# A change to a kernel

A Trainium2 kernel in Tile. Each change is traced through the code before it is run; then its result is given, and at the end why.

## The inputs

From the reference program:

~~~python
kernel_name = 'mk_adj_resnorm_d2_adj_512_b98d68'
def setup_inputs(seed: int = 0):
    np.random.seed(seed)
    _w = jnp.asarray
    def _rec_inputs():
        import jax
        import jax.numpy as jnp
        _gk = jax.random.key(seed)
        x = -0.0002928 + 1 * jax.random.normal(jax.random.fold_in(_gk, 1), (32, 512, 512), jnp.float32)
        _a = jax.random.bernoulli(jax.random.fold_in(_gk, 2), 0.0625, (512, 512))
        _a = jnp.logical_or(_a, jnp.swapaxes(_a, -1, -2))
        _a = jnp.logical_or(_a, jnp.eye(512, dtype=bool))
        _af = _a.astype(jnp.float32)
        adj = _af
        return x, adj
    x, adj = _rec_inputs()
    def _L0_gnn_setup():
        import jax, jax.numpy as jnp
        import numpy as np
        B, N, D = (4, 2048, 512)
        H, HD = (8, 64)
        key = jax.random.key(seed)
        ks = jax.random.split(key, 6)
        x = jax.random.normal(ks[0], (B, N, D), dtype=jnp.float32)
        adj = (jax.random.uniform(ks[1], (N, N)) < 0.1).astype(jnp.float32)
        adj = jnp.maximum(adj, jnp.eye(N, dtype=jnp.float32))
        s = 0.02
        Wq = jax.random.normal(ks[2], (D, H * HD), dtype=jnp.float32) * s
        Wk = jax.random.normal(ks[3], (D, H * HD), dtype=jnp.float32) * s
        Wv = jax.random.normal(ks[4], (D, H * HD), dtype=jnp.float32) * s
        bq = jnp.zeros((H * HD,), dtype=jnp.float32)
        bk = jnp.zeros((H * HD,), dtype=jnp.float32)
        bv = jnp.zeros((H * HD,), dtype=jnp.float32)
        return {'x': x, 'adj': adj, 'Wq': Wq, 'bq': bq, 'Wk': Wk, 'bk': bk, 'Wv': Wv, 'bv': bv}
    _L0_gnn_all = _L0_gnn_setup()
    _L0_gnn_in = {k: v for k, v in _L0_gnn_all.items() if k in ('Wq', 'bq', 'Wk', 'bk', 'Wv', 'bv', )}
    del _L0_gnn_all
    def _L1_gnn_setup():
        import jax, jax.numpy as jnp
        import numpy as np
        B, N, D, O = (8, 4096, 512, 512)
        key = jax.random.key(seed)
        k1, k2, k3, k4 = jax.random.split(key, 4)
        x = jax.random.normal(k1, (B, N, D), dtype=jnp.float32)
        adj = jax.random.uniform(k2, (N, N), dtype=jnp.float32)
        weight = jax.random.normal(k3, (D, O), dtype=jnp.float32) * 0.02
        bias = jax.random.normal(k4, (O,), dtype=jnp.float32) * 0.02
        return {'x': x, 'adj': adj, 'weight': weight, 'bias': bias}
    _L1_gnn_all = _L1_gnn_setup()
    _L1_gnn_in = {k: v for k, v in _L1_gnn_all.items() if k in ('weight', 'bias', )}
    del _L1_gnn_all
    return {
        "x": x,
        "adj": adj,
        "L0_gnn_Wq": _L0_gnn_in["Wq"],
        "L0_gnn_bq": _L0_gnn_in["bq"],
        "L0_gnn_Wk": _L0_gnn_in["Wk"],
        "L0_gnn_bk": _L0_gnn_in["bk"],
        "L0_gnn_Wv": _L0_gnn_in["Wv"],
        "L0_gnn_bv": _L0_gnn_in["bv"],
        "L1_gnn_weight": _L1_gnn_in["weight"],
        "L1_gnn_bias": _L1_gnn_in["bias"],
    }
~~~

## The kernel

This version passes the check below. Parts that the changes do not touch are left out, as marked.

~~~python
from contextlib import ExitStack
import concourse.bass as bass
import concourse.tile as tile
from concourse import mybir
from concourse.masks import make_identity
from concourse._compat import with_exitstack
FP = mybir.dt.float32
FR = mybir.dt.float32r
I32 = mybir.dt.int32
U8 = mybir.dt.uint8
AF = mybir.ActivationFunctionType
ALU = mybir.AluOpType
AX = mybir.AxisListType
EPS = 1e-5
# ... lines 15 to 25 stand in the diff
BOUND = 1.0e20
def load_row(nc, pool, v, name):
    t = pool.tile([P, v.shape[0]], FP, name=name)
    nc.sync.dma_start(t, bass.AP(tensor=v.tensor, offset=v.offset, ap=[[0, P], [1, v.shape[0]]]))
    return t
def load_col(nc, pool, v, name):
    t = pool.tile([P, v.shape[0] // P], FP, name=name)
    nc.sync.dma_start(t, v.rearrange("(c p) -> p c", p=P))
    return t
def load_weight(pool, w, name, queue):
    t = pool.tile([P, w.shape[0] // P, w.shape[1]], FP, name=name)
# ... lines 37 to 39 left out
def general_kernel(ctx: ExitStack, tc, x, adj, Wq, bq, Wk, bk, Wv, bv, W1, b1, out):
    nc = tc.nc
    B, N, D = x.shape
    H = Wq.shape[1] // HD
    NB, DB = N // P, D // P
    root = float(HD) ** 0.5
    consts = ctx.enter_context(tc.tile_pool(name="g_consts", bufs=1))
    work = ctx.enter_context(tc.tile_pool(name="g_work", bufs=1))
    psum = ctx.enter_context(tc.tile_pool(name="g_psum", bufs=1, space=bass.MemoryType.PSUM))
    ident = consts.tile([P, P], FP, name="g_ident")
# ... lines 50 to 52 left out
    wq = load_weight(consts, Wq, "g_wq", nc.scalar)
    wk = load_weight(consts, Wk, "g_wk", nc.sync)
    wv = load_weight(consts, Wv, "g_wv", nc.scalar)
    w1 = load_weight(consts, W1, "g_w1", nc.scalar)
    bq_c = load_col(nc, consts, bq, "g_bq")
    bk_c = load_col(nc, consts, bk, "g_bk")
    bv_r = load_row(nc, consts, bv, "g_bv")
    b1_r = load_row(nc, consts, b1, "g_b1")
    adj_s = consts.tile([P, NB, N], FP, name="g_adj")
# ... lines 62 to 64 left out
    def transpose(dst, src):
        for c in range(NB):
            pt = psum.tile([P, NB, P], FP, name="g_pt")
            for m in range(NB):
                nc.tensor.transpose(pt[:, m, :], src[:, c, m * P:(m + 1) * P], ident)
            nc.vector.tensor_copy(dst[:, :, c * P:(c + 1) * P], pt)
    def product(dst, left, right, bias=None, col=None):
# ... lines 72 to 94 left out
    adjT = consts.tile([P, NB, N], FP, name="g_adjT")
    transpose(adjT, adj_s)
    with tc.For_i(0, B, 1) as b:
# ... lines 98 to 104 left out
        product(q, wq, flip, col=bq_c)
        product(k, wk, flip, col=bk_c)
        product(v, flip, wv, bias=bv_r)
# ... lines 108 to 139 left out
        product(z, y, w1)
        nc.vector.tensor_add(rows, rows, z)
        norm(rows)
        nc.sync.dma_start(out[bass.ds(b, 1)].rearrange("o (c p) d -> p (o c) d", p=P), rows)
def gnn_resnorm_kernel(tc, *args):
    nc = tc.nc
    with tc.tile_pool(name="verdict", bufs=1) as keep:
        verdict = keep.tile([1, 1], I32, name="verdict")
        fast_kernel(tc, verdict, *args)
        amiss = nc.values_load(verdict[0:1, 0:1], min_val=0, max_val=1,
# ... lines 150 to 155 stand in the diff
    B, N, D = x.shape
    H = Wq.shape[1] // HD
# ... lines 158 to 164 stand in the diff
    psum = ctx.enter_context(tc.tile_pool(name="psum", bufs=1, space=bass.MemoryType.PSUM))
    passing = ctx.enter_context(tc.tile_pool(name="passing", bufs=2, space=bass.MemoryType.DRAM))
# ... lines 167 to 181 stand in the diff
            place_squares(IN[b, d], x[b], d)
    def place_squares(t, rows, d):
# ... lines 184 to 209 stand in the diff
    nc.gpsimd.memset(ones, 1.0)
    eps = consts.tile([P, 1], FP, name="eps")
    nc.gpsimd.memset(eps, EPS)
    zero = consts.tile([P, 1], FP, name="zero")
    nc.gpsimd.memset(zero, 0.0)
    watched = consts.tile([P, 2, NB, GROUP], FP, name="watched")
    nc.gpsimd.memset(watched, 0.0)
    adjT = consts.tile([P, NB, N], FR, name="adjT")
    inexact = consts.tile([P, NB], FP, name="inexact")
    gap = consts.tile([P, NB, N], U8, name="gap")
    def adjacency(c):
        turned = work.tile([P, N], FP, name="attT")
        nc.vector.transpose(turned, adj_s[:, c, :, :].rearrange("p j f -> p (j f)"))
# ... lines 223 to 319 stand in the diff
            RSTD[b + which] = work.tile([P, 2 * NB], FP, name="rstd", bufs=3)
            SHIFT[b + which] = work.tile([P, 2 * NB], FP, name="shift", bufs=3)
        st = work.tile([P, nc.vector.BN_STATS_DIM], FP, name="bnst")
        nc.vector.bn_stats(st, X[b][:, c, :])
        nc.vector.bn_aggr(STAT[b + which][:, which * NB + c, :], st)
    def square_root(t, slots):
        nc.scalar.activation(RSTD[t][:, slots], STAT[t][:, slots, 1], AF.Sqrt, bias=eps)
    def invert_root(t, slots):
        rstd = RSTD[t][:, slots]
        nc.vector.reciprocal(rstd, rstd)
        nc.vector.scalar_tensor_tensor(SHIFT[t][:, slots], STAT[t][:, slots, 0], -1.0, rstd,
                                       op0=ALU.mult, op1=ALU.mult)
    def normalise(t, slot):
# ... lines 333 to 433 stand in the diff
        later = []
        for hp in range(g * PAIRS, (g + 1) * PAIRS):
            for j in range(NB):
                e = E[b, hp, j] = work.tile([P, 2, N], FP, name="e", bufs=8)
# ... lines 438 to 444 stand in the diff
                                                   op0=ALU.mult, op1=ALU.add)
                nc.scalar.activation(e, e, AF.Exp, scale=1.0 / root)
            added = [(add_exponentials, b, hp, j) for j in range(1, NB)]
            if hp % PAIRS:
                later = added
            else:
                run(added)
        return later
    def add_exponentials(b, hp, j):
        if j == 1:
            ES[b, hp] = work.tile([P, 2, N], FP, name="es", bufs=PAIRS)
        nc.gpsimd.tensor_add(ES[b, hp], ES[b, hp] if j > 1 else E[b, hp, 0], E[b, hp, j])
    def attend(b, hp):
        po = bank(N)
# ... lines 459 to 471 stand in the diff
        at = AT[b, hp] = work.tile([P, N], FP, name="attT")
        if (b, hp // PAIRS) == (B - 1, HP // PAIRS - 1):
            nc.scalar.activation(at, po, AF.Copy)
            return
        nc.vector.transpose(at, po)
        TURNED[b, hp] = passing.tile([P, N], FP, name="turned")
        nc.sync.dma_start(TURNED[b, hp], at)
    def fetch_rows(b, hp):
        rows = ROWS[b, hp] = work.tile([P, NB, P], FP, name="rows")
        turned = TURNED.pop((b, hp)).rearrange("(i r) (c j f) -> j r c i f", r=SQ, c=NB, f=SQ)
        for j in range(P // SQ):
            nc.sync.dma_start(rows[j * SQ:(j + 1) * SQ, :, :].rearrange("p c (i f) -> p c i f", f=SQ), turned[j])
    def fold_squares(b, hp):
# ... lines 485 to 498 stand in the diff
            nc.sync.dma_start(PASSED[b, hp // PAIRS], part.rearrange("p i c h -> p i (c h)"))
    def fetch_parts(b, g):
        part = PART[b, g].rearrange("p a c h -> p a (c h)")
        passed = PASSED.pop((b, g)).rearrange("(a r) i x -> i r a x", r=SQ)
        for i in range(P // SQ):
            nc.sync.dma_start(part[i * SQ:(i + 1) * SQ, :, :], passed[i])
    def add_up(b, g):
        both = work.tile([P, 2, NB, GROUP], FP, name="inverse")
        total, inverse = both[:, 0, :, :], both[:, 1, :, :]
        nc.vector.tensor_reduce(total, PART.pop((b, g)).rearrange("p a c h -> p c h a"), axis=AX.X, op=ALU.add)
        nc.vector.reciprocal(inverse, total)
        nc.gpsimd.tensor_add(watched, watched, both)
        INVERSE[b, g] = inverse
    def inverse_of(b, hp):
        first = 2 * hp % GROUP
# ... lines 514 to 521 left out
        cols = X[b][:, :, hp * P:(hp + 1) * P]
        nc.gpsimd.tensor_add(cols, cols, ROWS.pop((b, hp)))
    def last_residual(b, hp):
        pt = bank(NB, 2, HD)
# ... lines 526 to 528 left out
        cols = X[b][:, :, hp * P:(hp + 1) * P]
        nc.vector.tensor_add(cols, pt.rearrange("p c s d -> p c (s d)"), cols)
    def judge():
        seen = consts.tile([P, 3], FP, name="seen")
        nc.vector.tensor_reduce(seen[:, 0:2], watched.rearrange("p k c h -> p k (c h)"), axis=AX.X, op=ALU.add)
        nc.vector.tensor_reduce(seen[:, 2:3], inexact, axis=AX.X, op=ALU.add)
        well = consts.tile([P, 4], FP, name="well")
        nc.vector.tensor_scalar(well[:, 0:2], seen[:, 0:2], BOUND, None, op0=ALU.is_le)
        nc.vector.tensor_scalar(well[:, 2:3], seen[:, 2:3], 0.0, None, op0=ALU.is_equal)
        nc.vector.tensor_reduce(well[:, 3:4], well[:, 0:3], axis=AX.X, op=ALU.min)
        return well[:, 3:4]
    def run(units):
        for unit in units:
            unit[0](*unit[1:])
    still = work.tile([P, N], FP, name="attT")[:, 0:P]
    nc.vector.memset(still, 0.0)
# ... lines 545 to 597 stand in the diff
        lo, hi = which * NB, (which + 1) * NB
        return [(square_root, t, slice(lo, hi)), (invert_root, t, slice(lo, hi))] + [
# ... lines 600 to 607 stand in the diff
        merged = []
# ... lines 609 to 756 stand in the diff
    import numpy as np
    import concourse.bacc as bacc
    from concourse.bass_utils import run_bass_kernel_spmd
    nc = bacc.Bacc("TRN2", target_bir_lowering=False, num_devices=1)
    arrays, args = {}, []
    for name in _INS:
        a = np.ascontiguousarray(inputs[name])
        arrays[f"in_{name}_dram"] = a
        args.append(nc.dram_tensor(f"in_{name}_dram", a.shape, mybir.dt.from_np(a.dtype), kind="ExternalInput").ap())
    shape = arrays["in_x_dram"].shape
# ... lines 767 to 771 left out
~~~

## The check

Each version is built for the chip and then run in the instruction-level simulator with its race detector on. The run must end, and the outputs must be finite and agree with the reference within bounds. A version can fail by a data race, a semaphore race, a deadlock, NaN or inf, wrong values, a read of memory that it has not written, or a refusal by the build. The simulator fills memory that was never written with NaN and refuses most reads of bytes that still belong to an earlier tile. Tile gives a tile its slot at its first write; tiles of one tag take their slots in the order in which the code first writes them, while other ready work may be reordered; a deadlock over slots is found when the kernel is built.

## Change 1, to the kernel above

~~~diff
--- before.py
+++ after.py
@@ -15,11 +15,8 @@
 NEG = -1.0e9
 P = 128
 HD = 64
-FACTORS = {1: ("A11", "B11"), 2: ("A12", "B21"), 3: ("S4", "B22"), 4: ("A22", "T4"),
-           5: ("S1", "T1"), 6: ("S2", "T2"), 7: ("S3", "T3")}
-ORDER = (1, 5, 6, 7, 2, 3, 4)
-A_AT = {"A11": 0, "A12": 1, "A21": 2, "S3": 2, "A22": 3, "S1": 4, "S2": 5, "S4": 6}
-B_AT = {"B11": 0, "B21": 1, "B12": 2, "T3": 2, "B22": 3, "T1": 4, "T2": 5, "T4": 6}
+EPSILON = 2.0 ** -12
+SHRINK = 1.0 - 2.0 ** -13
 SQ = 32
 XIN = 4
 GROUP = 4
@@ -150,6 +147,7 @@
                                skip_runtime_bounds_check_because="it is a comparison's result, 0 or 1")
         with tc.If(amiss > 0):
             general_kernel(tc, *args)
+HIGH, REST, BOTH = 0, 1, 2
 @with_exitstack
 def fast_kernel(ctx: ExitStack, tc, verdict, x, adj, Wq, bq, Wk, bk, Wv, bv, W1, b1, out):
     nc = tc.nc
@@ -158,7 +156,7 @@
     HP = H // 2
     NB = N // P
     DB = D // P
-    assert N == 512 and D == 512 and H * HD == D and B > 2
+    assert N == 512 and D == 512 and H * HD == D and B > 3
     root = float(HD) ** 0.5
     consts = ctx.enter_context(tc.tile_pool(name="consts", bufs=1))
     work = ctx.enter_context(tc.tile_pool(name="work", bufs=2))
@@ -167,15 +165,19 @@
     ctx.enter_context(tc.manual_schedule())
     def bank(*shape):
         return psum.tile([P, *shape], FP, name="bank", tag="bank", bufs=8)
+    def plain(t):
+        return t.bitcast(FP)
     X, IN = {}, {}
-    half = N // 2
+    def rows_tile(b):
+        if b == B - 1:
+            return work.tile([P, NB, D], FP, name="xlast", tag="wv", bufs=1)
+        return work.tile([P, NB, D], FP, name="xs", bufs=2)
     def load(b):
-        X[b] = work.tile([P, NB, D], FP, name="xT" if b == B - 1 > 1 else "xs", bufs=1 if b == B - 1 > 1 else 2)
+        X[b] = rows_tile(b)
         nc.sync.dma_start(X[b], x[b].rearrange("(c p) d -> p c d", p=P))
-    def load_block(b, c, cols=slice(0, D)):
-        if (b, c) not in IN:
-            IN[b, c] = work.tile([P, D], FP, name="xin", bufs=XIN)
-        nc.sync.dma_start(IN[b, c][:, cols], x[b, c * P:(c + 1) * P, cols])
+    def load_block(b, c):
+        IN[b, c] = work.tile([P, D], FP, name="xin", bufs=XIN)
+        nc.sync.dma_start(IN[b, c], x[b, c * P:(c + 1) * P, :])
     def load_squares(b):
         for d in range(DB):
             IN[b, d] = work.tile([P, N // SQ, SQ], FP, name="xin", bufs=XIN)
@@ -184,26 +186,26 @@
         for i in range(P // SQ):
             cols = rows[:, d * P + i * SQ:d * P + (i + 1) * SQ]
             nc.sync.dma_start(t[i * SQ:(i + 1) * SQ, :, :], cols.rearrange("(j r) f -> r j f", r=SQ))
-    def load_factors(w, name, t=None):
-        if t is None:
-            t = consts.tile([P, 7, 2, half], FP, name=name)
-        for s in range(2):
-            nc.sync.dma_start(t[:, 2 * s:2 * s + 2, :, :].rearrange("p a c f -> p (a c) f"),
-                              w[:, s * half:(s + 1) * half].rearrange("(c p) f -> p c f", p=P))
-        return t
-    wq = consts.tile([P, 7, 2, half], FP, name="wq")
-    def load_factor(name, r, c):
-        nc.sync.dma_start(wq[:, B_AT[name], :, :], Wq[r * half:(r + 1) * half, c * half:(c + 1) * half].rearrange(
-            "(c p) f -> p c f", p=P))
-    for c in range(2):
-        load_block(0, c, slice(0, half))
-    load_factor("B11", 0, 0)
-    for c in range(2):
-        load_block(0, c, slice(half, D))
-    for c in (2, 3):
+    RAW = {}
+    def load_raw(which, w, m):
+        if m % 2 == 0:
+            RAW[which, m // 2] = work.tile([P, 2, DB, P], FP, name="e", bufs=8)
+        nc.sync.dma_start(RAW[which, m // 2][:, m % 2, :, :],
+                          w[:, m * P:(m + 1) * P].rearrange("(c p) f -> p c f", p=P))
+    def load_halves(which, w, name, bufs):
+        for i in range(2):
+            RAW[which, i] = work.tile([P, 2, D], FP, name=name, bufs=bufs)
+            nc.sync.dma_start(RAW[which, i], w[2 * i * P:2 * (i + 1) * P, :].rearrange("(c p) f -> p c f", p=P))
+    load_block(0, 0)
+    load_raw("q", Wq, 0)
+    for c in range(1, NB):
         load_block(0, c)
-    for name, r, c in (("B21", 1, 0), ("B12", 0, 1), ("B22", 1, 1)):
-        load_factor(name, r, c)
+    load_raw("k", Wk, 0)
+    bq_c = load_col(nc, consts, bq, "bq_c")
+    bk_c = load_col(nc, consts, bk, "bk_c")
+    for m in range(1, DB):
+        load_raw("q", Wq, m)
+        load_raw("k", Wk, m)
     ident = consts.tile([P, P], FP, name="ident")
     make_identity(nc, ident)
     ones = consts.tile([P, 1], FP, name="ones")
@@ -223,97 +225,102 @@
         nc.scalar.activation(adjT[:, c, :], turned, AF.Copy)
         nc.vector.tensor_scalar(gap[:, c, :], turned, 0.0, None, op0=ALU.is_equal)
     def look_for_low_half(c):
-        kept = work.tile([P, N], FR, name="high")
+        kept = work.tile([P, N], FR, name="kept", tag="turn")
         squares = adj_s[:, c, :, :].rearrange("p j f -> p (j f)")
         nc.scalar.activation(kept, squares, AF.Copy)
         cut = work.tile([P, N], FP, name="attT")
-        nc.vector.tensor_tensor(cut, squares, kept.bitcast(FP), op=ALU.not_equal)
+        nc.vector.tensor_tensor(cut, squares, plain(kept), op=ALU.not_equal)
         nc.vector.tensor_reduce(inexact[:, c:c + 1], cut, axis=AX.X, op=ALU.add)
     XT, QT, KT, V = {}, {}, {}, {}
-    def sum_weights(w, n):
-        b11, b21, b12, b22, t1, t2, t4 = (w[:, i, :, :] for i in range(7))
-        nc.vector.tensor_sub(*((t1, b12, b11), (b12, b22, b12), (t2, b22, t1), (t4, b21, t2))[n])
-    def combine(w, bias, which=range(4)):
-        for n in which:
-            sum_weights(w, n)
-        width = bias.shape[1] // 2
-        nc.vector.tensor_sub(bias[:, width:], bias[:, width:], bias[:, :width])
-    def combine_rows(t, engine=nc.gpsimd, which=range(3)):
-        a11, a12, a21, _, s1, s2, s4 = (t[:, i, :, :] for i in range(7))
-        for n in which:
-            engine.tensor_sub(*((s2, s1, a11), (a21, a11, a21), (s4, a12, s2))[n])
-    def x_transpose(b, c, sides=(0, 1)):
-        if b not in XT:
-            XT[b] = work.tile([P, 7, 2, half], FP, name="xT", bufs=1)
-        xt = XT[b]
-        pt = bank(2, 2, P)
-        for d in (2 * s + k for s in sides for k in range(2)):
-            nc.tensor.transpose(pt[:, d // 2, d % 2, :], IN[b, c][:, d * P:(d + 1) * P], ident)
-        below, cols, lo, hi = c // 2, slice(c % 2 * P, (c % 2 + 1) * P), sides[0], sides[-1] + 1
-        nc.scalar.activation(xt[:, 2 * below + lo:2 * below + hi, :, cols], pt[:, lo:hi, :, :], AF.Copy)
-        if below:
-            nc.vector.tensor_add(xt[:, A_AT["S1"], :, cols], pt[:, 1, :, :], xt[:, A_AT["A21"], :, cols])
+    def split_high(high, a):
+        nc.scalar.activation(high, a, AF.Copy, scale=EPSILON * SHRINK)
+    def split_rest(rest, high, a):
+        nc.vector.scalar_tensor_tensor(rest, plain(high), -1.0 / EPSILON, a, op0=ALU.mult, op1=ALU.add)
+    def split_both(both, high, rest, engine=nc.gpsimd):
+        engine.tensor_sub(both, plain(high), plain(rest))
+    def split_weight(high, rest, both, w, temp):
+        nc.scalar.activation(high, w, AF.Copy, scale=SHRINK / EPSILON)
+        nc.scalar.activation(temp, w, AF.Copy, scale=SHRINK)
+        nc.vector.scalar_tensor_tensor(rest, w, 1.0 / EPSILON, plain(high), op0=ALU.mult, op1=ALU.subtract)
+        nc.gpsimd.tensor_sub(both, plain(rest), plain(temp))
+    def factors(name="factors"):
+        return work.tile([P, 3, DB, N], FR, name=name, tag="factors", bufs=1)
+    def x_transpose(c):
+        if c == 0:
+            XT[0] = factors()
+        pt = bank(DB, P)
+        for d in range(DB):
+            nc.tensor.transpose(pt[:, d, :], IN[0, c][:, d * P:(d + 1) * P], ident)
+        high, rest, both = (XT[0][:, f, :, c * P:(c + 1) * P] for f in range(3))
+        split_high(high, pt)
+        split_rest(rest, high, pt)
+        split_both(both, high, rest)
+    TURN = {}
     def turn_squares(b, d):
+        TURN[b, d] = work.tile([P, N], FP, name="turn", bufs=2)
+        nc.vector.transpose(TURN[b, d], IN[b, d].rearrange("p j f -> p (j f)"))
+    def split_x(b, d):
         if d == 0:
-            XT[b] = work.tile([P, 7, 2, half], FP, name="xT", bufs=1)
-        xt = XT[b]
-        nc.vector.transpose(xt[:, d // 2:d // 2 + 3:2, d % 2, :],
-                            IN[b, d].rearrange("p j f -> p (j f)").rearrange("p (a n) -> p a n", a=2))
-    def sum_rows(b):
-        xt = XT[b]
-        nc.gpsimd.tensor_add(xt[:, A_AT["S1"], :, :], xt[:, A_AT["A21"], :, :], xt[:, A_AT["A22"], :, :])
-        combine_rows(xt)
-    def block_product(pm, t, w, i, turned=False, parts=(0, 1)):
-        left, right = FACTORS[i]
-        left, right = t[:, A_AT[left], :, :], w[:, B_AT[right], :, :]
-        if turned:
-            left, right = right, left
-        for r in parts:
-            for d in range(2):
-                nc.tensor.matmul(pm[:, r, :], left[:, d, r * P:(r + 1) * P], right[:, d, :],
-                                 start=(d == 0), stop=(d == 1))
-    def project(b, which, i, pm=None):
-        w, bias, store = {"q": (wq, bq_c, QT), "k": (wk, bk_c, KT), "v": (wv, bv_r, V)}[which]
-        values = which == "v"
-        if i == 1:
-            store[b] = [work.tile([P, NB, half] if values else [P, 2, N], FP, name=which, bufs=3 if values else 2) for _ in range(2)]
-        if values:
-            c11, c12 = (t[:, 0:2, :] for t in store[b])
-            c21, c22 = (t[:, 2:4, :] for t in store[b])
-        else:
-            c11, c12 = (t[:, :, 0:half] for t in store[b])
-            c21, c22 = (t[:, :, half:] for t in store[b])
-        if pm is None:
-            pm = bank(2, half)
-            block_product(pm, XT[b], w, i, turned=not values)
-        add = nc.vector.tensor_add
-        if i in (1, 5):
-            out_, s = (c11, 0) if i == 1 else (c22, 1)
-            if values:
-                add(out_, pm, bias[:, None, s * half:(s + 1) * half].to_broadcast([P, 2, half]))
-            else:
-                for r in range(2):
-                    nc.scalar.activation(out_[:, r, :], pm[:, r, :], AF.Identity,
-                                         bias=bias[:, 2 * s + r:2 * s + r + 1])
-        elif i == 6:
-            add(c12, pm, c11)
-        elif i == 7:
-            add(c21, pm, c12)
-            nc.gpsimd.tensor_add(c12, c12, c22)
-            nc.gpsimd.tensor_add(c22, c22, c21)
-        else:
-            into = {2: c11, 3: c12, 4: c21}[i]
-            add(into, pm, into)
+            XT[b] = factors()
+        high, rest, both = (XT[b][:, f, d, :] for f in range(3))
+        a = TURN.pop((b, d))
+        split_high(high, a)
+        split_rest(rest, high, a)
+        split_both(both, high, rest)
     def flips(b):
-        return [(turn_squares, b, d) for d in range(DB)] + [(sum_rows, b)] if b < B else []
-    def projections(b):
         if b >= B:
             return []
-        units = [(project, b, which, i) for which in "qkv" for i in ORDER]
-        for n in (5, 12):
-            units[n:n + 4] = units[n + 2:n + 4] + units[n:n + 2]
-        return units
-    STAT, RSTD, SHIFT, HIGH, LOW = {}, {}, {}, {}, {}
+        return [(turn_squares, b, 0), (turn_squares, b, 1), (split_x, b, 0), (turn_squares, b, 2), (split_x, b, 1),
+                (turn_squares, b, 3), (split_x, b, 2), (split_x, b, 3)]
+    SEQUENCE = [(which, m) for m in range(DB) for which in "qk"]
+    CHUNK, KEPT = {}, {}
+    AHEAD = 3
+    def chunks():
+        return [work.tile([P, DB, P], FR, name="stream", bufs=3 * AHEAD) for _ in range(3)]
+    def make_chunk(which, m):
+        CHUNK[0, which, m] = made = chunks()
+        w = RAW[which, m // 2][:, m % 2, :, :]
+        split_weight(*made, w, work.tile([P, DB, P], FR, name="temp", tag="turn"))
+        for f, part in enumerate(made):
+            KEPT[which, m, f] = passing.tile([P, DB, P], FP, name=f"kept_{which}{m}{f}", bufs=1)
+            nc.sync.dma_start(KEPT[which, m, f], plain(part))
+    def fetch_chunk(n):
+        b, (which, m) = n // len(SEQUENCE), SEQUENCE[n % len(SEQUENCE)]
+        if b >= B:
+            return
+        CHUNK[b, which, m] = chunks()
+        for f, part in enumerate(CHUNK[b, which, m]):
+            nc.sync.dma_start(plain(part), KEPT[which, m, f])
+    def three_passes(near, far, left, right):
+        for f, pm in ((HIGH, near), (REST, near), (BOTH, far)):
+            for d in range(DB):
+                nc.tensor.matmul(pm, left(f, d), right(f, d), start=(f != REST and d == 0),
+                                 stop=(f != HIGH and d == DB - 1))
+    def project(b, which, m):
+        bias, store = {"q": (bq_c, QT), "k": (bk_c, KT)}[which]
+        n = b * len(SEQUENCE) + SEQUENCE.index((which, m))
+        if b == 0 and n + AHEAD < len(SEQUENCE):
+            make_chunk(*SEQUENCE[n + AHEAD])
+        near, far = bank(N), bank(N)
+        w, xt = CHUNK.pop((b, which, m)), XT[b]
+        three_passes(near, far, lambda f, d: w[f][:, d, :], lambda f, d: xt[:, f, d, :])
+        if n + AHEAD >= len(SEQUENCE):
+            fetch_chunk(n + AHEAD)
+        t = store[b, m] = work.tile([P, N], FP, name=which, bufs=DB)
+        nc.scalar.activation(t, near, AF.Identity, bias=bias[:, m:m + 1], scale=1.0 + EPSILON)
+        nc.vector.tensor_add(t, far, t)
+    def project_values(b, r):
+        near, far = bank(N), bank(N)
+        xt = XT[b]
+        three_passes(near, far, lambda f, d: xt[:, f, d, r * P:(r + 1) * P], lambda f, d: wv[:, f, d, :])
+        t = V[b, r] = work.tile([P, N], FP, name="v", bufs=NB)
+        nc.vector.scalar_tensor_tensor(t, near, 1.0 + EPSILON, bv_r, op0=ALU.mult, op1=ALU.add)
+        nc.vector.tensor_add(t, far, t)
+    def projections(b):
+        return [(project, b, which, m) for which, m in SEQUENCE] if b < B else []
+    def values(b):
+        return [(project_values, b, r) for r in range(NB)] if b < B else []
+    STAT, RSTD, SHIFT, HIGHS, LOWS = {}, {}, {}, {}, {}
     def statistics(b, which, c):
         if b + which not in STAT:
             STAT[b + which] = work.tile([P, 2 * NB, 2], FP, name="stat", bufs=3)
@@ -333,101 +340,74 @@
         row = X[t - slot // NB][:, slot % NB, :]
         nc.scalar.activation(row, row, AF.Identity, bias=SHIFT[t][:, slot:slot + 1],
                              scale=RSTD[t][:, slot:slot + 1])
-    def split_high(b, d):
-        if b == B - 2 and d > 1:
-            both = work.tile([P, 2, NB, P], FR, name="k", bufs=2)
-            high, low = both[:, 0, :, :], both[:, 1, :, :]
+    def split(b, d):
+        cols = X[b][:, :, d * P:(d + 1) * P]
+        if b == B - 2:
+            high = work.tile([P, NB, P], FR, name="high", tag="q", bufs=DB)
+            low = work.tile([P, NB, P], FR, name="low", tag="k", bufs=DB)
         else:
-            high = work.tile([P, NB, P], FR, name="high")
-            low = work.tile([P, NB, P], FR, name="low")
-        HIGH[b, d], LOW[b, d] = high, low
-        nc.gpsimd.dma_start(high, X[b][:, :, d * P:(d + 1) * P])
-    def split_low(b, d):
-        cols = X[b][:, :, d * P:(d + 1) * P]
-        nc.vector.tensor_sub(LOW[b, d], cols, HIGH[b, d].bitcast(FP))
-        if b != B - 2:
+            halves = work.tile([P, 2, NB, P], FR, name="halves", tag="e", bufs=8)
+            high, low = halves[:, 0, :, :], halves[:, 1, :, :]
+        HIGHS[b, d], LOWS[b, d] = high, low
+        nc.scalar.activation(high, cols, AF.Copy)
+        if b == B - 2:
+            nc.vector.tensor_sub(low, cols, plain(high))
+        else:
+            nc.gpsimd.tensor_sub(low, cols, plain(high))
             nc.gpsimd.tensor_add(cols, cols, b1_r[:, None, d * P:(d + 1) * P].to_broadcast([P, NB, P]))
-    def split(b, d):
-        split_high(b, d)
-        split_low(b, d)
     def store(b, blocks=None):
         for c in blocks or ():
             nc.sync.dma_start(out[b, c * P:(c + 1) * P, :], X[b][:, c, :])
         if blocks is None:
             nc.sync.dma_start(out[b].rearrange("(c p) d -> p c d", p=P), X[b])
     def turn_over(b):
-        store(b - 2)
+        if b > 1:
+            store(b - 2)
         load(b)
-    YT, MIX = {}, {}
+    YT = {}
+    def split_y(b, d, pm):
+        high, rest, both = (YT[b][:, f, d, :] for f in range(3))
+        split_high(high, pm)
+        split_rest(rest, high, pm)
+        split_both(both, high, rest)
     def aggregate(b, d):
         if d == 0:
-            YT[b] = work.tile([P, 7, 2, half], FP, name="yT", bufs=1)
-        yt = YT[b]
-        pm = bank(2, half)
-        parts = [part[:, m, :] for part in (LOW.pop((b, d)), HIGH.pop((b, d))) for m in range(NB)]
+            YT[b] = factors()
+        pm = bank(N)
+        parts = [part[:, m, :] for part in (LOWS.pop((b, d)), HIGHS.pop((b, d))) for m in range(NB)]
         for n, part in enumerate(parts):
-            nc.tensor.matmul(pm.rearrange("p a n -> p (a n)"), part, adjT[:, n % NB, :],
-                             start=(n == 0), stop=(n == 2 * NB - 1))
-        nc.scalar.activation(yt[:, d // 2:d // 2 + 3:2, d % 2, :], pm, AF.Copy)
-        if d >= 2:
-            nc.vector.tensor_add(yt[:, A_AT["S1"], d % 2, :], pm[:, 1, :], yt[:, A_AT["A21"], d % 2, :])
-        if d == DB - 1:
-            combine_rows(yt)
+            nc.tensor.matmul(pm, part, adjT[:, n % NB, :], start=(n == 0), stop=(n == 2 * NB - 1))
+        split_y(b, d, pm)
     def split_rows(b, c):
-        if c > 1:
-            both = work.tile([P, 2, D], FR, name="k", bufs=2)
-            high, low = both[:, 0, :], both[:, 1, :]
-        else:
-            high = work.tile([P, D], FR, name="high")
-            low = work.tile([P, D], FR, name="low")
-        HIGH[b, c], LOW[b, c] = high, low
+        halves = work.tile([P, 2, D], FR, name="halves", tag="e", bufs=8)
+        high, low = halves[:, 0, :], halves[:, 1, :]
+        HIGHS[b, c], LOWS[b, c] = high, low
         row = X[b][:, c, :]
         nc.scalar.activation(high, row, AF.Copy)
-        nc.vector.tensor_sub(low, row, high.bitcast(FP))
+        nc.vector.tensor_sub(low, row, plain(high))
     def add_bias(b, c):
         nc.gpsimd.tensor_add(X[b][:, c, :], X[b][:, c, :], b1_r)
     def aggregate_rows(b):
-        yt = YT[b] = work.tile([P, 7, 2, half], FP, name="yT", bufs=1)
-        banks = [bank(2, half) for _ in range(DB)]
+        banks = [bank(N) for _ in range(DB)]
         for c in range(NB):
             for d, pm in enumerate(banks):
-                for part in (LOW[b, c], HIGH[b, c]):
-                    nc.tensor.matmul(pm.rearrange("p a n -> p (a n)"), part[:, d * P:(d + 1) * P], adjT[:, c, :],
-                                     start=(c == 0 and part is LOW[b, c]), stop=(c == NB - 1 and part is HIGH[b, c]))
+                for part in (LOWS[b, c], HIGHS[b, c]):
+                    nc.tensor.matmul(pm, part[:, d * P:(d + 1) * P], adjT[:, c, :],
+                                     start=(c == 0 and part is LOWS[b, c]), stop=(c == NB - 1 and part is HIGHS[b, c]))
+        YT[b] = factors()
         for d, pm in enumerate(banks):
-            block = yt[:, d // 2:d // 2 + 3:2, d % 2, :]
-            if d == 1:
-                nc.vector.tensor_copy(block, pm)
-            else:
-                nc.scalar.activation(block, pm, AF.Copy)
-            if d >= 2:
-                nc.vector.tensor_add(yt[:, A_AT["S1"], d % 2, :], pm[:, 1, :], yt[:, A_AT["A21"], d % 2, :])
-        combine_rows(yt)
-    def convolve(b, i):
-        pm = bank(2, half)
-        block_product(pm, YT[b], w1, i)
-        x11, x12, x21, x22 = (X[b][:, 2 * r:2 * r + 2, s * half:(s + 1) * half] for r in range(2) for s in range(2))
-        if i == 1:
-            MIX[b] = work.tile([P, 2, half], FP, name="mix", tag="q" if b >= B - 3 else "low", bufs=2)
-            nc.scalar.activation(MIX[b], pm, AF.Copy)
-        if i in (6, 7):
-            mixed = MIX[b]
-            if b == B - 1:
-                MIX[b] = work.tile([P, 2, half], FP, name="mix", tag="q", bufs=2)
-            nc.vector.tensor_add(MIX[b], pm, mixed)
-            for block in (x12,) if i == 6 else (x21, x22) if b == B - 1 else (x22,):
-                nc.gpsimd.tensor_add(block, block, MIX[b])
-        for block in {1: (x11,), 5: (x12, x22), 2: (x11,), 3: (x12,), 4: (x21,)}.get(i, ()):
-            if i > 1 or b < B - 1:
-                nc.vector.tensor_add(block, pm, block)
-        if i == 2 and b == B - 1:
-            nc.gpsimd.tensor_add(x11, x11, MIX[b])
-        if i == 4 and b < B - 1:
-            nc.gpsimd.tensor_add(x21, x21, MIX[b])
+            split_y(b, d, pm)
+    def convolve(b, r):
+        near, far = bank(N), bank(N)
+        yt = YT[b]
+        three_passes(near, far, lambda f, d: yt[:, f, d, r * P:(r + 1) * P], lambda f, d: w1[:, f, d, :])
+        row = X[b][:, r, :]
+        nc.vector.scalar_tensor_tensor(row, near, 1.0 + EPSILON, row, op0=ALU.mult, op1=ALU.add)
+        nc.vector.tensor_add(row, far, row)
     def aggregation(b):
         return [[(f, b, d) for d in range(DB)] if b >= 0 else [] for f in (split, aggregate)]
     def convolution(b):
-        return [(convolve, b, i) for i in (1, 2, 5, 6, 7, 3, 4)] if b >= 0 else []
+        return [(convolve, b, r) for r in range(NB)] if b >= 0 else []
     E, ES, OUT, AT, ROWS, SQUARES, PART, INVERSE, TURNED, PASSED = ({} for _ in range(10))
     PAIRS = GROUP // 2
     def scores(b, g):
@@ -438,7 +418,7 @@
                 ps = [bank(N) for _ in range(2)]
                 for s in range(2):
                     lanes = slice(s * HD, (s + 1) * HD)
-                    keys, queries = KT[b][hp // 2][lanes, hp % 2, :], QT[b][hp // 2][lanes, hp % 2, :]
+                    keys, queries = KT[b, hp][lanes, :], QT[b, hp][lanes, :]
                     nc.tensor.matmul(ps[s], keys[:, j * P:(j + 1) * P], queries, start=True, stop=True)
                 for s in range(2):
                     nc.vector.scalar_tensor_tensor(e[:, s, :], gap[:, j, :], NEG * root, ps[s],
@@ -459,13 +439,11 @@
         for j in range(NB):
             e = E.pop((b, hp, j))
             for s in range(2):
-                h = 2 * (hp % 2) + s
-                values = V[b][hp // 2][:, j, h * HD:(h + 1) * HD]
-                nc.tensor.matmul(po[s * HD:(s + 1) * HD, :], values, e[:, s, :],
+                h = 2 * hp + s
+                nc.tensor.matmul(po[s * HD:(s + 1) * HD, :], V[b, j][:, h * HD:(h + 1) * HD], e[:, s, :],
                                  start=(j == 0), stop=(j == NB - 1))
-        if (b, hp // PAIRS) != (B - 1, HP // PAIRS - 1):
-            late = (b, hp) == (0, 1)
-            SQUARES[b, hp] = work.tile([P, 2, N], FP, name="v" if late else "e", bufs=3 if late else 8)
+        if (b, hp // PAIRS) != (B - 1, HP // PAIRS - 1) and (b, hp) != (0, 1):
+            SQUARES[b, hp] = work.tile([P, 2, N], FP, name="e", bufs=8)
         OUT[b, hp] = po
     def turn_out(b, hp):
         po = OUT.pop((b, hp))
@@ -485,14 +463,18 @@
         if hp % PAIRS == 0:
             PART[b, hp // PAIRS] = work.tile([P, P // SQ, NB, GROUP], FP, name="part", bufs=1)
         part = PART[b, hp // PAIRS]
-        if (b, hp // PAIRS) == (B - 1, HP // PAIRS - 1):
-            square = work.tile([P, 2, N], FP, name="v", bufs=3)
+        es = ES.pop((b, hp))
+        if (b, hp // PAIRS) == (B - 1, HP // PAIRS - 1) or (b, hp) == (0, 1):
+            squares = [work.tile([P, N], FP, name="square", tag="turn") for _ in range(2)]
+            for s in range(2):
+                nc.vector.transpose(squares[s], es[:, s, :])
         else:
             square = SQUARES.pop((b, hp))
-        nc.vector.transpose(square.rearrange("p s n -> p (s n)"), ES.pop((b, hp)).rearrange("p s n -> p (s n)"))
+            nc.vector.transpose(square.rearrange("p s n -> p (s n)"), es.rearrange("p s n -> p (s n)"))
+            squares = [square[:, s, :] for s in range(2)]
         for s in range(2):
             nc.vector.tensor_reduce(part[:, :, :, 2 * (hp % PAIRS) + s].rearrange("p i c -> p c i"),
-                                    square[:, s, :].rearrange("p (c i f) -> p c i f", c=NB, f=SQ), axis=AX.X,
+                                    squares[s].rearrange("p (c i f) -> p c i f", c=NB, f=SQ), axis=AX.X,
                                     op=ALU.add)
         if hp % PAIRS == PAIRS - 1:
             PASSED[b, hp // PAIRS] = passing.tile([P, P // SQ, NB * GROUP], FP, name="passed")
@@ -545,53 +527,41 @@
     pm = bank(P)
     for _ in range(7):
         nc.tensor.matmul(pm, still, still, start=True, stop=True)
+    for c in range(NB):
+        x_transpose(c)
+        if c < AHEAD:
+            make_chunk(*SEQUENCE[c])
     first = projections(0)
-    for c in range(2):
-        x_transpose(0, c, (0,))
-    one, two = bank(2, half), bank(2, half)
-    block_product(one, XT[0], wq, 1, turned=True, parts=(0,))
-    for c in range(2):
-        x_transpose(0, c, (1,))
-    block_product(one, XT[0], wq, 1, turned=True, parts=(1,))
-    x_transpose(0, 2)
-    wk = consts.tile([P, 7, 2, half], FP, name="wk")
-    nc.scalar.activation(wk[:, 0, 0, 0:1], zero, AF.Copy)
-    bq_c = load_col(nc, consts, bq, "bq_c")
-    load_factors(Wk, "wk", wk)
-    bk_c = load_col(nc, consts, bk, "bk_c")
-    wv = load_factors(Wv, "wv")
+    load_halves("v", Wv, "e", 8)
     bv_r = load_row(nc, consts, bv, "bv_r")
-    adj_s = work.tile([P, NB, N // SQ, SQ], FP, name="yT", bufs=1)
+    adj_s = work.tile([P, NB, N // SQ, SQ], FP, name="xs", bufs=2)
     for c in range(NB):
         place_squares(adj_s[:, c, :, :], adj, c)
-    if B > 1:
-        load_squares(1)
-    load(0)
-    w1 = load_factors(W1, "w1")
+    wv = work.tile([P, 3, DB, N], FR, name="wv", bufs=1)
+    w1 = consts.tile([P, 3, DB, N], FR, name="w1")
+    w1_raw = work.tile([P, DB, D], FP, name="xs", bufs=2)
+    nc.sync.dma_start(w1_raw, W1.rearrange("(c p) f -> p c f", p=P))
     b1_r = load_row(nc, consts, b1, "b1_r")
-    if B > 1:
-        load(1)
-    x_transpose(0, 3)
-    block_product(two, XT[0], wq, 2, turned=True)
-    for n in (0, 2, 1):
-        sum_weights(wq, n)
-        combine_rows(XT[0], nc.vector, ({0: 0, 2: 1, 1: 2}[n],))
-    project(0, "q", 1, one)
-    combine(wq, bq_c, (3,))
-    run(first[1:3])
-    sum_weights(wk, 0)
-    run(first[3:4])
-    project(0, "q", 2, two)
-    combine(wk, bk_c, (1, 2, 3))
-    run(first[5:9])
-    combine(wv, bv_r)
-    run(first[9:10])
+    load_squares(1)
+    def split_matrix(t, w, i, temp):
+        split_weight(*(t[:, f, 2 * i:2 * i + 2, :] for f in range(3)), w, temp)
+    def split_values_weight(i):
+        split_matrix(wv, RAW["v", i], i, work.tile([P, 2, N], FR, name="temp2", tag="es", bufs=PAIRS))
+    def split_last_weight(i):
+        split_matrix(w1, w1_raw[:, 2 * i:2 * i + 2, :], i, work.tile([P, 2, N], FR, name="temp2", tag="es", bufs=PAIRS))
+    run(first[:5])
+    for i in range(2):
+        split_values_weight(i)
+    run(first[5:6])
     for c in range(NB):
         adjacency(c)
-        run(first[10 + c:11 + c])
-    run(first[14:16])
     later = scores(0, 0)
-    run(first[16:18] + later + first[18:])
+    run(later)
+    run(first[6:])
+    run(values(0))
+    run(flips(1))
+    for i in range(2):
+        split_last_weight(i)
     def norm(t, which):
         if t - which < 0:
             return []
@@ -600,8 +570,8 @@
             (normalise, t, slot) for slot in range(lo, hi)]
     def folds(b, g):
         return [(fold_squares, b, hp) for hp in range(g * PAIRS, (g + 1) * PAIRS)]
-    def survey(b):
-        return [(statistics, b, 1, c) for c in range(NB)] if b >= 0 else []
+    def survey(b, which=1):
+        return [(statistics, b, which, c) for c in range(NB)] if b >= 0 else []
     def residuals(b, g):
         return [[(f, b, hp) for hp in range(g * PAIRS, (g + 1) * PAIRS)] for f in (scale_rows, add_rows)]
     def merge(units, behind):
@@ -609,148 +579,109 @@
         for k in range(max(len(units), len(behind))):
             merged += units[k:k + 1] + (behind[k] if k < len(behind) else [])
         return merged
-    def units_of(b):
-        made, turned = projections(b + 1), flips(b + 2)
-        splits, gathered = aggregation(b - 1)
+    def first_slot(b):
         old, seen = norm(b - 1, 1), survey(b - 2)
-        fresh, young = ([(statistics, b - 1, 0, c) for c in range(NB)], norm(b - 1, 0)) if b else ([], [])
+        fresh, young = survey(b - 1, 0), norm(b - 1, 0)
         scaled, added = residuals(b, 0)
         if b == B - 1:
-            first, second = folds(b, 1)
-            fetched = [(fetch_parts, b, 1)]
-            behind = [fresh[:2], fresh[2:], young[:1] + scaled[:1], young[1:3] + [first], young[3:5] + [second],
-                      young[5:] + fetched + splits[:1], splits[1:] + scaled[1:]]
-            return [merge(convolution(b - 2), behind),
-                    added + gathered[:2] + seen + gathered[2:3] + old[:2] + gathered[3:]]
-        ready = [(turn_over, b)] if b > 1 else []
-        if old:
-            behind = [seen[:2], seen[2:], old[:2], old[2:4] + fresh[:2], old[4:] + ready + fresh[2:]] + [
-                [u] for u in young]
-        elif b:
-            behind = [ready + fresh] + [[u] for u in young]
-            behind += [[(look_for_low_half, c)] for c in range(NB)]
+            behind = [fresh + scaled[:1], young + scaled[1:] + added + folds(b, 1)[:1],
+                      folds(b, 1)[1:] + [(fetch_parts, b, 1)]]
+            return [(add_up, b, 0)] + merge(convolution(b - 2), behind)
+        ready = [(turn_over, b)]
+        if b == 0:
+            behind = [[(look_for_low_half, c) for c in range(2)], [(look_for_low_half, c) for c in range(2, 4)],
+                      ready, [], [], []]
         else:
-            behind = [[]] + [[(sum_weights, w1, n)] for n in range(4)]
-        behind += [[] for _ in range(11 - len(behind))]
-        behind += [splits[:1], scaled + added, splits[1:2]]
-        slot0 = merge(made[:16], behind)
-        values = made[16:]
+            behind = [seen[:2], seen[2:] + old[:2], old[2:] + fresh[:2], ready + fresh[2:], young[:2], young[2:]]
+        behind += [scaled + added]
+        return [(add_up, b, 0)] + merge(projections(b + 1), behind)
+    def second_slot(b):
+        splits, gathered = aggregation(b - 1)
         scaled, added = residuals(b, 1)
-        slot1 = values[:3] + gathered[:1] + splits[2:3] + gathered[1:2] + splits[3:] + scaled[:1]
-        slot1 += values[3:]
-        if b == B - 2 > 0:
-            slot1 += [(load, B - 1)]
-        slot1 += gathered[2:3] + turned[:1] + gathered[3:]
+        if b == B - 1:
+            return splits + gathered
+        units = merge(values(b + 1), [splits[:1], splits[1:2], splits[2:3], splits[3:]])
+        units += [(add_up, b, 1)] + gathered[:2] + scaled[:1] + gathered[2:] + [(take_scores, b + 1, 0)]
+        if b == B - 2:
+            units += [(load, B - 1)]
         convolved = convolution(b - 1) if b < B - 2 else []
-        slot1 += merge(convolved, [scaled[1:] + added[:1] + turned[1:2], turned[2:3], turned[3:4], [], [], [],
-                                   added[1:] + turned[4:]])
-        return [slot0, slot1]
-    GROUPS = H // GROUP
-    groups = [(b, g) for b in range(B) for g in range(GROUPS)]
-    for i, (b, g) in enumerate(groups):
-        for hp in range(g * PAIRS, (g + 1) * PAIRS):
-            attend(b, hp)
-            if i < len(groups) - 1 and (i or hp == 0):
-                fold_squares(b, hp)
-            if hp % PAIRS == PAIRS - 1 and i < len(groups) - 1:
-                fetch_rows(b, hp - 1)
-                if i:
+        units += merge(convolved, [scaled[1:] + added[:1], added[1:]])
+        return units + flips(b + 2)
+    def take_scores(b, g):
+        run(scores(b, g))
+    for b in range(B):
+        for g in range(H // GROUP):
+            last = (b, g) == (B - 1, H // GROUP - 1)
+            late = b == g == 0
+            for hp in range(g * PAIRS, (g + 1) * PAIRS):
+                attend(b, hp)
+                if not last and not (late and hp == 1):
+                    fold_squares(b, hp)
+                if hp % PAIRS == PAIRS - 1 and not last:
+                    fetch_rows(b, hp - 1)
+                    if not late:
+                        fetch_parts(b, g)
+                turn_out(b, hp)
+                if hp % PAIRS == PAIRS - 1 and not last:
+                    fetch_rows(b, hp)
+            if g == 0:
+                later = scores(b, 1)
+                if late:
+                    fold_squares(b, 1)
                     fetch_parts(b, g)
-            turn_out(b, hp)
-            if i == hp == 0:
-                run(flips(1))
-            if hp % PAIRS == PAIRS - 1 and i < len(groups) - 1:
-                fetch_rows(b, hp)
-        if g == 0:
-            slots = units_of(b)
-        if i < len(groups) - 1:
-            later = scores(*groups[i + 1])
-            if i == 0:
-                fold_squares(b, 1)
-                fetch_parts(b, g)
-            slots[g].insert(3 if i else 8, (add_up, b, g))
-        if g == 0 and b + 2 < B:
-            load_squares(b + 2)
-        for unit in slots[g]:
-            run([unit])
-            if unit[0] == convolve or unit[0] == project and unit[3] == 7:
+                if b + 2 < B:
+                    load_squares(b + 2)
+                units = first_slot(b)
+                run(units[:2])
                 run(later)
-                later = []
-        run(later)
-        later = []
-    add_up(B - 1, GROUPS - 1)
+                run(units[2:])
+            else:
+                run(second_slot(b))
+    add_up(B - 1, H // GROUP - 1)
     t = B - 1
-    rest, last = convolution(t - 1), convolution(t)
+    rest, final = convolution(t - 1), convolution(t)
     for hp in range(HP - PAIRS, HP):
         last_residual(t, hp)
     for c in range(NB):
         statistics(t, 0, c)
     for c in range(NB):
         add_bias(t - 1, c)
-    run(rest[:1])
-    run(norm(t - 1, 1)[2:])
-    if t > 1:
-        store(t - 2)
-    ahead = norm(t, 0)
-    run(ahead[:1] + rest[1:2] + ahead[1:2])
-    seen = survey(t - 1)
+    ahead, behind = norm(t, 0), survey(t - 2) + norm(t - 1, 1)
+    run(rest[:1] + ahead[:2] + rest[1:2])
     for c in range(NB):
         run(ahead[2 + c:3 + c])
         split_rows(t, c)
-        if c == 0:
-            add_bias(t, c)
-        if c == 2:
-            well = judge()
-        run(rest[2 + c:3 + c])
-        if c > 0:
-            add_bias(t, c)
-    run(rest[2 + NB:])
+        add_bias(t, c)
+        if c < 2:
+            run(rest[2 + c:3 + c])
+    run(behind)
+    store(t - 2)
     aggregate_rows(t)
-    halves = {}
-    spare = work.tile([P, NB, 2, nc.vector.BN_STATS_DIM], FP, name="part", bufs=1)
-    def half_statistics(c, s):
-        if c not in halves:
-            halves[c] = spare[:, c, :, :]
-        nc.vector.bn_stats(halves[c][:, s, :], X[t][:, c, s * half:(s + 1) * half])
-    def close(c):
-        nc.vector.bn_aggr(STAT[t + 1][:, NB + c, :], halves[c])
+    well = judge()
+    run(survey(t - 1))
+    next_ = norm(t, 1)
     for table, name, shape in ((STAT, "stat", (2 * NB, 2)), (RSTD, "rstd", (2 * NB,)), (SHIFT, "shift", (2 * NB,))):
         table[t + 1] = work.tile([P, *shape], FP, name=name, bufs=3)
-    next_ = norm(t, 1)
-    run(seen[:2])
-    beside = {1: seen[2:3], 2: seen[3:] + next_[:1], 5: next_[1:4], 6: next_[4:]}
-    upper, lower = slice(NB, NB + 2), slice(NB + 2, 2 * NB)
-    for unit in last:
-        run([unit] + beside.get(unit[2], []))
-        if unit[2] == 7:
-            for c in range(2):
-                half_statistics(c, 0)
-        if unit[2] == 6:
+    for r, unit in enumerate(final):
+        run([unit])
+        statistics(t, 1, r)
+        slot = slice(NB + r, NB + r + 1)
+        square_root(t + 1, slot)
+        invert_root(t + 1, slot)
+        if r == NB - 1:
+            row = X[t][:, r, :]
+            nc.vector.tensor_scalar(row, row, STAT[t + 1][:, NB + r, 0:1], RSTD[t + 1][:, NB + r:NB + r + 1],
+                                    op0=ALU.subtract, op1=ALU.mult)
+        else:
+            normalise(t + 1, NB + r)
+        store(t, [r])
+        if r == 0:
+            run(next_)
             store(t - 1)
-        if unit[2] == 3:
-            for c in range(2):
-                half_statistics(c, 1)
-                close(c)
-            square_root(t + 1, upper)
-        if unit[2] == 7:
+        if r == 1:
             pm = bank(N)
             nc.tensor.matmul(pm[0:1, 0:1], well, ones[:, 0:1], start=True, stop=True)
             nc.vector.tensor_scalar(verdict, pm[0:1, 0:1], P - 0.5, None, op0=ALU.is_lt)
-    invert_root(t + 1, upper)
-    for c in range(2):
-        normalise(t + 1, NB + c)
-        store(t, [c])
-    for c in (2, 3):
-        half_statistics(c, 1)
-        half_statistics(c, 0)
-        close(c)
-    square_root(t + 1, lower)
-    invert_root(t + 1, lower)
-    normalise(t + 1, NB + 2)
-    row = X[t][:, 3, :]
-    nc.vector.tensor_scalar(row, row, STAT[t + 1][:, NB + 3, 0:1], RSTD[t + 1][:, NB + 3:NB + 4],
-                            op0=ALU.subtract, op1=ALU.mult)
-    store(t, [3, 2])
 _INS = ["x", "adj", "L0_gnn_Wq", "L0_gnn_bq", "L0_gnn_Wk", "L0_gnn_bk", "L0_gnn_Wv", "L0_gnn_bv",
         "L1_gnn_weight", "L1_gnn_bias"]
 def kernel(**inputs):
~~~

### Trace

1. Hunks in order.
- Constants: `FACTORS`, `A_AT`, `B_AT` go; `EPSILON`, `SHRINK`, `HIGH/REST/BOTH` come.
- `rows_tile`: X in tag `xs` (2 slots), the last X in tag `wv`.
- Raw weights go to tag `e` (8 slots).
- Setup: `kept` moves to tag `turn`.
- `split_*`, `factors` (1 slot, [P,3,DB,N]), `stream` (9 slots), DRAM `kept_*`, `three_passes`, new `project` and `project_values`.
- Aggregation and convolution: `halves` in `e`, or tags `q`/`k` for b = B-2.
- Scores and attend: indexing per pair; squares of (0,1) and of the last group in `turn`.
- Prologue: `adj_s` and `w1_raw` in `xs`, `temp2` in `es` (PAIRS = 2 slots).
- Main loop rewritten as `first_slot` and `second_slot`, and the tail rewritten.

2. Does the three-product identity hold? Let a = a' + r and w = w' + u. Stored for a: high = εa', rest = r, both = εa' - r. Stored for w: high = w'/ε, rest = u/ε, both = u/ε - w'. near = a'w' + ru/ε. far = a'u - εa'w' - ru/ε + rw'. Then (1+ε)near + far = a'w' + ru + a'u + rw' = aw. `scale=1.0 + EPSILON` on near and the plain add of far match this.

3. Are the PSUM flags right? `start=(f != REST and d == 0)`: near starts at HIGH, d=0, continues through REST, and stops at REST, d=3. far starts and stops within BOTH. Each is [P,512] fp32, one whole bank. The two groups sit in separate banks, so neither start clears the other's written-bits, which the Trainium skill's PSUM page gives as the hazard.

4. Engine legality. `split_both` on gpsimd reads `high` and `rest` from SBUF only. `split_rest` reads `pt` or `pm` from PSUM on vector, one PSUM input beside one SBUF input. Outputs are four bytes wide. Nothing illegal shows here.

5. Space, which is close. Fixed tiles: w1 24576, adjT 8192, gap 2048, bv_r and b1_r 4096, ident 512, watched 128, small ones about 256: 39808. Work: xs 16384, xin 8192, e 32768, turn 4096, attT 4096, rows 4096, factors 24576, stream 18432, q, k and v 24576, wv 24576, es 8192: 169984. Small work tiles about 960, verdict 32. The total is about 210784 bytes against about 208 KiB. It fits by about 2 KB.

6. `factors`, one slot. x_transpose writes XT[0]; `values(0)` reads it last; `flips(1)` then writes XT[1]. Middle trip b=5: `values(6)` reads XT[6], `aggregate(4,0)` takes the slot, `convolve(4,·)` reads it, `flips(7)` takes it. Last trips: YT[29] lives through `first_slot(31)`, YT[30] through `rest`, whose four units are issued before `aggregate_rows(31)`. Each handover follows the old tile's last reader.

7. `xs`, two slots: adj_s, w1_raw, X[0], X[1]. X[0] is loaded by `turn_over(0)`, after all four `look_for_low_half` units. X[1] follows `split_last_weight`. `turn_over(2)` stores X[0] after `old`. For `wv`, `load(31)` follows `values(31)`. These orders close.

8. `e`, eight slots. Raw q and k take four and raw v two. All eight chunks are made by `first[:5]` (n+3 reaches 7), and the raw v tiles are split before `scores(0,0)`. Its eight E tiles therefore find two fresh slots and six whose readers are already issued. SQUARES[0,0] takes an attended E slot. This closes.

9. `stream` and `turn`. Three chunks are ahead, nine tiles; `fetch_chunk(n+3)` comes after the matmuls of chunk n. `flips` holds at most two TURN tiles at once. Neither asks for a slot whose last reader is issued later.

10. `es`, two slots. Who holds them at each first write? In code order:
- `split_values_weight(0)` and `(1)`: temp2 v0 and v1. Last readers are the gpsimd subtractions just issued.
- `later = scores(0, 0)` writes ES[0,0] through `run(added)`; `run(later)` writes ES[0,1]. Both slots are now held.
- `for i in range(2): split_last_weight(i)` asks for temp2 w0 and w1 in the same tag.
Are ES[0,0] and ES[0,1] finished by then? Their only later use is `es = ES.pop((b, hp))` and `nc.vector.transpose(...)` in `fold_squares`. The first `fold_squares(0, 0)` comes in the main loop after `attend(0, 0)`, below the `split_last_weight` calls. `run(first[6:])`, `values(0)` and `flips(1)` do not touch ES. So w0 needs a slot whose release hangs on an instruction issued later.

11. Could engines simply run past this in the written order? `split_weight` for i=0: scalar writes high(0), then `nc.scalar.activation(temp, ...)`, which waits for the vector transpose of ES[0,0]. For i=1, scalar's high(1) stands behind that temp. Vector issues rest(0), then rest(1), which reads `plain(high)` of i=1 and so waits on scalar. The transpose in `fold_squares(0, 0)` stands behind rest(1) in vector's queue, and the Trainium skill (PSUM page) gives ScalarE and VectorE strict FIFO queues. The chain is: scalar temp(0) waits for the fold, the fold waits behind rest(1), rest(1) waits for high(1), and high(1) waits behind temp(0). That is a closed cycle.

12. Could a reorder break it? The fold's own inputs (ES[0,0], an E slot freed by `attend(0,0)`) do not need w1, so hoisting it above rest(1) would open the ring. The kernel enters `tc.manual_schedule()`, whose name says that the written order is kept; how strictly is not printed. Every other shared tag above is laid out so that the written order alone suffices, which leaves this as the only place that needs a reorder.

13. Remaining places. At b = B-2, `split` uses tags `q` and `k` after the last scores are issued. The tail's stat, rstd and shift tables take third slots. `squares` of (0,1) in `turn` follow `flips(1)`. No unwritten read shows.

14. Weighing. The arithmetic, banks and space hold. The `es` tag asks two slots to serve two live sums and two new temporaries, with the release written later; in the written order this forms a cycle over scalar and vector. The forecast is a slot deadlock found at the build, with doubt only over how much the schedule may move.

Verdict before the run: it deadlocks (chance of passing: 22 in 100).

### Result

The version deadlocked.

~~~text
DeadlockException: Deadlock detected!
Tile temp2_657 (needed by I-659, InstActivation from kernel.py::243) is waiting for a slot of tag 'es' of pool 'work' (bufs=2); all of that tag's slots are held by es_482, es_518.
Tile bank_733 (needed by I-735, InstMatmult from kernel.py::422) is waiting for a slot of tag 'bank' (without tag= or offset=, a tile's tag is its name) of pool 'psum' (bufs=8); all of that tag's slots are held by bank_667, bank_685, bank_709, bank_710, bank_717, bank_718, bank_725, bank_726.
If the tiles on a line above must be live at the same time, raise bufs= for their tag or give some of them another tag.
  line 699, in kernel: with tile.TileContext(nc) as tc:
~~~

## Trying a fix

Step 10 of the trace found this fault: `temp2_657`, written by the activation I-659, is the first `temp2` of `split_last_weight`, and `es_482` and `es_518` are ES[0,0] and ES[0,1]. `bank_733`, wanted by the score matmul at kernel.py::422, is stuck downstream, since vector cannot drain the eight banks.

~~~diff
--- before.py
+++ after.py
@@ -556,4 +556,6 @@
     for c in range(NB):
         adjacency(c)
+    for i in range(2):
+        split_last_weight(i)
     later = scores(0, 0)
     run(later)
@@ -561,6 +563,4 @@
     run(values(0))
     run(flips(1))
-    for i in range(2):
-        split_last_weight(i)
     def norm(t, which):
         if t - which < 0:
~~~

The four `temp2` tiles now precede both sums in tag `es`, and each is released by a gpsimd subtraction written before the next claimant needs it. `w1_raw` is already requested in its own `xs` slot, and `w1` is a constant, so the move adds no tile and no byte. Scalar now waits earlier for the W1 load, which depends on nothing later. The risk left is a fault in the untested main loop or tail, or in the split arithmetic's rounding. Chance of passing: 80 in 100.

The patched version passed the check.

The run confirms that claiming both W1 temporaries before the sums removes the deadlock, and that the main loop and tail pass the check; the patched version was not run on a chip. The patch cures the fault for the check and keeps the whole change. It gives up the W1 split's place behind the first scores: they are now written after that split.

## Why change 1 failed

The message reports that both slots of `es` are still held when the first W1 temporary asks for one; the readers that would free them stand in the code. The cycle comes from the code, in the order that `tc.manual_schedule()` suggests. Before the change, `work.tile([P, 2, N], FP, name="es", bufs=PAIRS)` was the only printed claim on the tag, and W1 was prepared by the subtractions of `sum_weights`, without a temporary. The values' temporaries came before the scores and did no harm.

On a chip. The build stops while the instructions are being ordered, so no program exists and nothing reaches a chip.

The trace in hindsight. The forecast before the first run was right. Step 10 decided it by listing who holds the two `es` slots when `split_last_weight` runs, and step 11 traced the ring over scalar and vector.

Step 9 is false about `stream`: while `n + AHEAD < len(SEQUENCE)` in trip 0, `project` calls `make_chunk(*SEQUENCE[n + AHEAD])` before the matmuls of chunk n, when chunks n to n+2 hold all nine slots. It asks for slots whose last readers are written later. Step 12's statement that in every other shared tag the written order alone suffices holds for `stream`, but not because each release is written before the request. The patched version keeps those lines and builds: the matmuls that free the slots are on the tensor engine and need nothing from the instructions that wait for them, so no cycle forms.

Step 12 rested on the name of `tc.manual_schedule()`. The result settles that the builder did not move the fold ahead. The patched version, which only moves the `split_last_weight` loop, shows that the other tags build. The trace did not foresee the full `bank` tag, likely a consequence.

To carry over. When a temporary borrows another tile's tag in a manually scheduled kernel, list the tiles holding its slots at its first write and, if they hold all of that tag's slots, check that the last use of one of them is written earlier, or at least is not, does not need and is not queued behind any of these: the waiting instruction, anything queued behind it on its engine, or an instruction that needs one of those, directly or through others.
